# A change to a kernel

A Trainium2 kernel in raw Bass. Each change is traced through the code before it is run; then its result is given, and at the end why.

## The inputs

The reference program's inputs, by name, type and shape:

~~~text
L0_attn_x: float32 [4, 1024, 256]
L0_attn_wq: float32 [256, 256]
L0_attn_wk: float32 [256, 256]
L0_attn_wv: float32 [256, 256]
L0_attn_wo: float32 [256, 256]
L0_ffn_router_w: float32 [256, 8]
L0_ffn_router_b: float32 [8]
L0_ffn_w1: float32 [8, 256, 1024]
L0_ffn_b1: float32 [8, 1024]
L0_ffn_w2: float32 [8, 1024, 256]
L0_ffn_b2: float32 [8, 256]
L0_c: float32 [4, 256]
L0_wmod: float32 [256, 1536]
~~~

## The kernel

This version passes the check below. Parts that the changes do not touch are left out, as marked.

~~~python
from contextlib import ExitStack
import concourse.bass as bass
from concourse import mybir
ALU = mybir.AluOpType
ACT = mybir.ActivationFunctionType
AX = mybir.AxisListType
F32 = mybir.dt.float32
BF16 = mybir.dt.bfloat16
I32 = mybir.dt.int32
U32 = mybir.dt.uint32
P = 128
B, T, D = 4, 1024, 256
N = B * T
NT = T // P
NTALL = N // P
KD = D // P
NH, HD = 16, 16
HG = 4
NG = NH // HG
TOPK = 64
E, DFF, CAP = 8, 1024, 512
FO = DFF // P
CC = CAP // P
ROW = D + E
BIG = 1.0e30
TAKEN = -3.0e38
EPS = 1e-5
def build_kernel(nc, x, wq, wk, wv, wo, router_w, router_b, w1, b1, w2, b2, c, wmod, out):
    with ExitStack() as ctx:
        def sb(name, shape, dt=F32):
            return ctx.enter_context(nc.sbuf_tensor(name, shape, dt))
        def sem(name):
            return ctx.enter_context(nc.semaphore(name))
        out_rows = out.rearrange("b t d -> (b t) d")
        h_table = nc.dram_tensor("h_table", [N, ROW], F32, kind="Internal").ap()
        gb_table = nc.dram_tensor("gb_table", [B, D], F32, kind="Internal").ap()
        ps = ctx.enter_context(nc.psum_tensor("ps", [P, 8, 512], F32))
# ... lines 38 to 40 left out
        ones_f = sb("ones_f", [P, P])
# ... lines 42 to 51 left out
        bad_f = sb("bad_f", [1, 1], I32)
        probs = sb("probs", [P, NTALL, E])
# ... lines 54 to 59 stand in the diff
        wo_nat = sba("wo_nat", [P, KD, D])
        half_neg = sba("half_neg", [P, NT])
        w_t = sba("w_t", [P, KD, 3 * D])
        wo_t = sba("wo_t", [P, KD, D])
        mod_t = sba("mod_t", [P, 6, KD, B])
        mod_b = sba("mod_b", [P, 6, KD])
# ... lines 66 to 72 stand in the diff
        out_v = out.rearrange("b (n p) d -> b p n d", p=P)
        h_v = h_table.rearrange("(b n p) d -> b p n d", b=B, p=P)
        fst = ExitStack()
        def sf(name, shape, dt=F32):
            return fst.enter_context(nc.sbuf_tensor(name, shape, dt))
# ... lines 78 to 83 left out
        mv2 = sf("mv2", [P, NT, 2])
        var_e2 = sf("var_e2", [P, NT])
        rstd2 = sf("rstd2", [P, NT])
        y_mx = sf("y_mx", [P, 2, NT, 3 * NH])
        y_cnt = sf("y_cnt", [P, NT])
        y_ext = sf("y_ext", [P, 3])
        y_hi = sf("y_hi", [P, 1])
        y_lo = sf("y_lo", [P, 1])
        y_most = sf("y_most", [P, 1])
        y_abs1 = sf("y_abs", [P, 3 * NH, HD])
        y_val1 = sf("y_val", [P, 3 * NH, HD])
# ... lines 95 to 101 stand in the diff
        vv = sf("vv", [P, 2, NT, NH, HD + 1])
        k_st = sf("k_st", [P, 2, NT, HG, 2, HD])
        q_st = sf("q_st", [P, 2, NT, HG, 2, HD])
        o_tok = sf("o_tok", [P, NT, NH, HD])
# ... lines 106 to 126 left out
        n_lo = sf("n_lo", [P, 1])
        z_lo = sf("z_lo", [P, 4, HG])
        good = sf("good", [P, 5])
# ... lines 130 to 140 left out
        bc = sf("bc", [P, 2 * D])
        logit = sf("logit", [P, NT, E])
        l_max = sf("l_max", [P, NT])
# ... lines 144 to 157 left out
        f_const, f_ones = sem("f_const"), sem("f_ones")
        f_x, f_xr, f_xfree = (sem(n) for n in ("f_x", "f_xr", "f_xfree"))
        f_var, f_rstd, f_xhat, f_hT, f_yev, f_one, f_keep, f_cnt = (sem(n) for n in (
            "f_var", "f_rstd", "f_xhat", "f_hT", "f_yev", "f_one", "f_keep", "f_cnt"))
        f_full = [sem(f"f_full{i}") for i in range(3)]
        f_free = [sem(f"f_free{i}") for i in range(3)]
        f_mfull, f_mfree, f_stage = sem("f_mfull"), sem("f_mfree"), sem("f_stage")
        f_kp, f_cnr, f_uq, f_wk, f_pv, f_O, f_osb = (sem(n) for n in (
            "f_kp", "f_cnr", "f_uq", "f_wk", "f_pv", "f_O", "f_osb"))
# ... lines 167 to 172 stand in the diff
        f_pr, f_out, f_var2, f_rstd2 = (sem(n) for n in ("f_pr", "f_out", "f_var2", "f_rstd2"))
        UNITS = (((1, 128, 384), (3, 384, 128)), ((0, 0, 512),), ((2, 256, 256), (6, 768, 256)), ((4, 512, 512),),
                 ((0, 512, 512),), ((1, 512, 512),), ((2, 512, 512),), ((3, 512, 512),), ((5, 640, 384), (7, 896, 128)))
        NU = len(UNITS)
        GA = B * NG
# ... lines 178 to 186 left out
        def heads(g):
            return slice(HG * g, HG * g + HG)
        def p_of(gi, u):
            return p_buf[:, (NU * gi + u) % PB]
        def y_of(b, t):
            if b == 0 and t % 2:
                return y_abs2, y_val2, y_one2[:, :, :]
# ... lines 194 to 199 stand in the diff
        def staged(kind, n):
            if n == 0:
                return 1 + (kind[0] == "Q") + 2 * int(kind[1])
            return 2 * n + 3 + (kind[0] == "Q")
        with nc.Block() as blk:
            @blk.tensor
            def _(pe):
# ... lines 207 to 210 left out
                def m_begin(k):
                    i = m_at[k] = len(m_at)
                    if i:
                        pe.wait_ge(f_mfree, i)
                def m_drained(k):
                    pe.wait_ge(f_mfree, m_at[k] + 1)
                def turn_c():
# ... lines 218 to 222 left out
                    m.then_inc(f_mfull, 1)
# ... lines 224 to 229 left out
                def first_mod():
# ... lines 231 to 233 left out
                    mod_cols(ps[:, 7, :], 0, 2).then_inc(f_mfull, 1)
# ... lines 235 to 277 left out
                def rows(kind, n):
# ... lines 279 to 286 left out
                    m.then_inc(f_mfull, 1)
                def zero_rank(n):
# ... lines 289 to 293 left out
                    pe.matmul(o, identb[:, :], back[:, :], start=False, stop=True).then_inc(f_mfull, 1)
                def own_key(n):
# ... lines 296 to 299 left out
                    m.then_inc(f_mfull, 1)
                def lost(n):
# ... lines 302 to 307 left out
                    m.then_inc(f_mfull, 1)
                def scores(gi, u):
# ... lines 310 to 319 left out
                    lo = 0
# ... lines 321 to 393 left out
                def turn_back(gi, c):
# ... lines 395 to 398 left out
                    m.then_inc(f_mfull, 1)
                def weights_o(b):
                    m_begin(("WO", b))
                    pe.wait_ge(f_woga, b + 1)
                    for k in range(KD):
                        for h in range(KD):
                            m = pe.transpose(ps[:, 7, k * D + h * P:k * D + (h + 1) * P], wo_ga[:, h, k * P:(k + 1) * P], ident[:, :])
                    m.then_inc(f_mfull, 1)
                def spread_mod(b):
                    m_begin(("BC", b))
                    pe.matmul(ps[:, 7, :], pick_b[:, :], mod_rows[:, 0:2 * D], start=True, stop=True).then_inc(f_mfull, 1)
                def turn_o(b, half):
                    u = ("OT", b, half)
                    begin(u)
                    pe.wait_ge(f_otok, 2 * b + half + 1)
                    for t in range(4 * half, 4 * half + 4):
                        for k in range(KD):
                            m = pe.transpose(buf(u)[:, k, (t % 4) * P:(t % 4 + 1) * P],
                                             o_tok[:, t].rearrange("p h d -> p (h d)")[:, k * P:(k + 1) * P], ident[:, :])
                    m.then_inc(full_of(u)[0], 1)
                def project_o(b, half):
                    u = ("P", b, half)
                    begin(u)
                    pe.wait_ge(*free_of(("OT", b, half)))
                    m_drained(("WO", b))
                    for t in range(4 * half, 4 * half + 4):
                        for k in range(KD):
                            m = pe.matmul(buf(u)[:, (t % 4) // 2, (t % 2) * D:(t % 2 + 1) * D], o_t[:, k, t * P:(t + 1) * P],
                                          wo_t[:, k, :], start=k == 0, stop=k == KD - 1)
                    m.then_inc(full_of(u)[0], 1)
                def turn_h(b, half):
                    u = ("HT", b, half)
                    begin(u)
                    for t in range(4 * half, 4 * half + 4):
                        pe.wait_ge(f_h2, NT * b + t + 1)
# ... lines 434 to 449 stand in the diff
                turn_w(0)
# ... lines 451 to 464 left out
                for gi in range(GA):
                    b, g = divmod(gi, NG)
                    n = gi + 1
                    more, pre, post = n < GA, b + 1 < B, b > 0
# ... lines 469 to 471 left out
                    if gi:
# ... lines 473 to 478 stand in the diff
                        pv(gi - 1, 8)
# ... lines 480 to 500 left out
                    if g == 0 and post:
                        turn_o(b - 1, 0)
# ... lines 503 to 505 left out
                    pv(gi, 3)
                    pv_late(gi)
                    if g == 0 and post:
# ... lines 509 to 523 stand in the diff
                        zero_rank(n)
                    pv(gi, 5)
                    if g == 0 and pre:
# ... lines 527 to 532 stand in the diff
                    pv(gi, 6)
                    if g == 0 and post:
# ... lines 535 to 558 stand in the diff
                    if b or half:
                        sp.wait_ge(f_xfree, 2 * b + half)
                    sp.dma_start(x_in[:, :, :], x_v[b, :, 4 * half:4 * half + 4]).then_inc(f_x, 16)
                def load_res(b):
                    if b:
                        sp.wait_ge(f_hout, 16 * b)
                    sp.dma_start(xr[:, :, 0:D], x_v[b]).then_inc(f_xr, 16)
                def store(b):
                    sp.wait_ge(f_x2, b + 1)
                    sp.dma_start(out_v[b], xr[:, :, 0:D]).then_inc(f_out, 16)
                def store_h(b):
                    sp.wait_ge(f_pr, b + 1)
                    sp.dma_start(h_v[b], xr[:, :, :]).then_inc(f_hout, 16)
                sp.dma_start(c_sb, c).then_inc(s_cload, 16)
                sp.dma_start(xr[:, 0:4, 0:D], x_v[0, :, 0:4]).then_inc(f_x0[0], 16)
# ... lines 574 to 577 left out
                sp.dma_start(xr[:, 4:8, 0:D], x_v[0, :, 4:8]).then_inc(f_x0[1], 16)
# ... lines 579 to 585 stand in the diff
                load_x(1, 1)
                load_x(2, 0)
                store(0)
                load_x(2, 1)
                load_x(3, 0)
                store_h(0)
                load_res(1)
                store(1)
                load_x(3, 1)
                store_h(1)
                load_res(2)
# ... lines 597 to 607 stand in the diff
                    ts = slice(4 * half, 4 * half + 4)
# ... lines 609 to 617 stand in the diff
                    pool.wait_ge(*free_of(("Y", b, t)))
# ... lines 619 to 621 left out
                    pool.tensor_tensor(qk[:, t], y_val[:, 0:2 * NH], y_one[:, 0:2 * NH], ALU.mult)
                    pool.tensor_tensor(vv[:, b % 2, t, :, 0:HD], y_val[:, 2 * NH:3 * NH], y_one[:, 2 * NH:3 * NH], ALU.mult)
                    pool.drain().then_inc(f_keep, 1)
                pool.memset(ident[:, :], 0.0)
                pool.memset(half_neg[:, :], -0.5)
# ... lines 627 to 630 left out
                pool.memset(ones_f[:, :], 1.0)
# ... lines 632 to 662 left out
                for h in range(HG):
                    lo = 32 * h
                    pool.affine_select(part_r[:, lo + HD:lo + 32], part_r[:, lo + HD:lo + 32], [[-1, HD]],
                                       ALU.not_equal, 1.0, base=-lo, channel_multiplier=1)
                    pool.affine_select(part_r[:, lo:lo + HD], part_r[:, lo:lo + HD], [[-1, HD]],
                                       ALU.not_equal, 1.0, base=-lo - HD, channel_multiplier=1)
# ... lines 669 to 679 left out
                for b in range(B):
# ... lines 681 to 694 stand in the diff
                    act.wait_ge(*full_of(("WT", i)))
# ... lines 696 to 708 left out
                def stage_half(half):
                    act.wait_ge(f_keep, 4 * half + 4)
                    ts = slice(4 * half, 4 * half + 4)
# ... lines 712 to 740 left out
                def rows(kind, n):
                    act.wait_ge(f_mfull, m_at[kind, n] + 1)
                    lo = 512 * int(kind[1])
# ... lines 744 to 746 left out
                    act.activation(out_r, ps[:, 7, :], ACT.Relu, scale=sgn[:, :]).then_inc(f_mfree, 1)
                def exps(gi, u):
# ... lines 749 to 751 left out
                    for a in range(2):
                        w = ("S", gi, u, a)
                        act.wait_ge(*full_of(w))
                        act.activation(p_of(gi, u)[:, 2 * a:2 * a + 2, :], buf(w), ACT.Exp, scale=0.25).then_inc(free_of(w)[0], 1)
                def out_bank(gi, c):
                    i = 2 * gi + c
                    act.wait_ge(f_O, i + 1)
                    if i:
                        act.wait_ge(f_mfull, m_at["O", (i - 1) // 2, (i - 1) % 2] + 1)
                    act.activation(o_sb[:, :], ps[:, 6, :], ACT.Copy).then_inc(f_osb, 1)
                def evict_t(kind, b, half):
# ... lines 763 to 771 stand in the diff
                take_w(0)
# ... lines 773 to 788 left out
                for gi in range(GA):
                    b, g = divmod(gi, NG)
                    n = gi + 1
                    more, pre, post = n < GA, b + 1 < B, b > 0
# ... lines 793 to 822 left out
                    if g == 0 and post:
                        evict_t("OT", b - 1, 0)
# ... lines 825 to 827 left out
                    if g == 0 and post:
                        evict_t("OT", b - 1, 1)
# ... lines 830 to 839 stand in the diff
                    exps(gi, 7)
                    if tiles:
                        count_kept(b + 1, t0 + 2)
                        evict_y(b + 1, t0 + 3)
# ... lines 844 to 857 stand in the diff
                    dve.wait_ge(f_mfull, m_at[k] + 1)
                def constants():
# ... lines 860 to 866 left out
                    dve.tensor_reduce(sgn[:, :], ident[:, :].rearrange("p (h s d) -> p s h d", s=2, d=HD)[:, 0], AX.XY, ALU.add)
# ... lines 868 to 887 left out
                def take_c():
                    m_full(("C",))
                    dve.tensor_copy(c_t[:, :, :], ps[:, 7, 0:KD * B].rearrange("p (k b) -> p k b", k=KD)).then_inc(f_mfree, 1)
                    dve.drain().then_inc(f_ct, 1)
                def take_first_mod():
# ... lines 893 to 895 left out
                    dve.tensor_scalar(mod_t[:, 1, :, :].rearrange("p k b -> p (k b)"), ps[:, 7, n:2 * n], 1.0, None,
                                      ALU.add).then_inc(f_mfree, 1)
# ... lines 898 to 913 left out
                def first_half_keys():
                    dve.wait_ge(f_mfree, m_at["K0", 0] + 1)
# ... lines 916 to 929 left out
                def first_half_queries():
                    dve.wait_ge(f_mfree, m_at["Q0", 0] + 1)
# ... lines 932 to 936 left out
                def second_half_keys():
                    dve.wait_ge(f_mfree, m_at["K1", 0] + 1)
# ... lines 939 to 951 left out
                def second_half_queries():
                    dve.wait_ge(f_mfree, m_at["Q1", 0] + 1)
# ... lines 954 to 957 left out
                def norm_stats(b, half):
# ... lines 959 to 962 left out
                    ts = slice(4 * half, 4 * half + 4)
# ... lines 964 to 969 left out
                    dve.tensor_scalar(var_e[:, ts], mv[:, ts, 1], EPS, None, ALU.add).then_inc(f_var, 1)
                def normalize(b, half):
                    dve.wait_ge(f_rstd, 2 * b + half + 1)
                    for t in range(4 * half, 4 * half + 4):
                        dve.tensor_scalar(x_in[:, t % 4, :], x_in[:, t % 4, :] if b else xr[:, t, 0:D], mv[:, t, 0:1], rstd[:, t:t + 1],
                                          ALU.subtract, ALU.mult).then_inc(f_xhat, 1)
                def modulate(b, half):
# ... lines 977 to 985 left out
                    dve.nop().then_inc(f_hT, 1)
                    dve.nop().then_inc(f_xfree, 1)
# ... lines 988 to 1009 left out
                def key_counts(n):
                    kx = kd[:, n % 2, :]
                    dve.wait_ge(f_mfree, m_at["K1", n] + 1)
# ... lines 1013 to 1029 left out
                def queries(n):
                    par = n % 2
                    dve.wait_ge(f_mfree, m_at["Q1", n] + 1)
# ... lines 1033 to 1036 left out
                def zero_rank(n):
                    m_full(("G", n))
                    dve.tensor_scalar(z_rank[:, :], ps[:, 7, 0:P], 15872.0, 2.0 ** -6, ALU.add, ALU.max).then_inc(f_mfree, 1)
                    dve.drain()
                    with nc.allow_low_precision("compared with half-integers of seven bits"):
                        dve.reciprocal(wk_r[:, :], z_rank[:, :]).then_inc(f_wk, 1)
                def losers(n):
# ... lines 1044 to 1049 left out
                    m.then_inc(f_mfree, 1)
                def negatives(n):
                    m_full(("W", n))
                    dve.tensor_tensor(neg_in[:, :, :], ps[:, 7, :].rearrange("p (h t) -> p h t", h=HG),
                                      thr_w[:, :].unsqueeze(1).to_broadcast([P, HG, P]), ALU.is_ge).then_inc(f_mfree, 1)
# ... lines 1055 to 1060 left out
                def out_rows_of(gi, c):
# ... lines 1062 to 1066 left out
                    dve.tensor_tensor(o_tok[:, 4 * c:4 * c + 4, heads(gi % NG), :], o4[:, :, :, 0:HD],
                                      o_inv[:, :, :].unsqueeze(3).to_broadcast([P, 4, HG, HD]), ALU.mult).then_inc(f_mfree, 1)
                    if gi % NG == NG - 1:
                        dve.drain().then_inc(f_otok, 1)
                def gate_weights(b):
                    if b == 0:
                        dve.wait_ge(s_ld, 16 * 3)
                    dve.tensor_copy(pick_b[:, :], ident[0:B, b:b + 1].to_broadcast([B, P]))
                    for k in range(KD):
                        dve.tensor_scalar(wo_ga[:, k, :], wo_nat[:, k, :], mod_t[:, 2, k, b:b + 1], None, ALU.mult)
                    dve.drain().then_inc(f_woga, 1)
                def take_weights(b):
                    m_full(("WO", b))
                    dve.tensor_copy(wo_t[:, :, :], ps[:, 7, :].rearrange("p (k d) -> p k d", k=KD)).then_inc(f_mfree, 1)
                def take_mod(b):
                    m_full(("BC", b))
                    dve.tensor_copy(bc[:, :], ps[:, 7, :]).then_inc(f_mfree, 1)
                def residual(b, half):
                    u = ("P", b, half)
                    if half == 0 and b:
                        dve.wait_ge(f_xr, 16 * b)
                    dve.wait_ge(*full_of(u))
# ... lines 1089 to 1104 stand in the diff
                        dve.wait_ge(f_out, 16 * (b + 1))
                    ts = range(4 * half, 4 * half + 4)
                    for t in ts:
                        h = xr[:, t, 0:D]
                        dve.scalar_tensor_tensor(h, h, mv2[:, t, 0:1], bc[:, D:2 * D], ALU.subtract, ALU.mult)
                    dve.drain()
# ... lines 1111 to 1135 stand in the diff
                normalize(0, 0)
                take_first_mod()
# ... lines 1138 to 1154 left out
                for gi in range(GA):
                    b, g = divmod(gi, NG)
                    n = gi + 1
                    more, pre, post = n < GA, b + 1 < B, b > 0
                    tiles = pre and g in (1, 2)
                    t0 = 4 * (g - 1)
# ... lines 1161 to 1166 stand in the diff
                        router_constants()
                        feature_limits(0)
                        finish_mod()
                    if tiles:
# ... lines 1171 to 1177 stand in the diff
                    if more:
                        key_counts(n)
                    if g == 0 and pre:
                        normalize(b + 1, 0)
                    if tiles:
# ... lines 1183 to 1189 stand in the diff
                    if more:
                        keys(n)
                    if tiles:
                        one_feature(b + 1, t0 + 2)
# ... lines 1194 to 1199 stand in the diff
                        residual(b - 1, 0)
                    if more:
# ... lines 1202 to 1211 left out
                        losers(n)
                    if g == 0 and post:
# ... lines 1214 to 1248 stand in the diff
            return gen.enter_context(nc.sbuf_tensor("gen_" + name, shape, dt))
        x_in = sg("x_in", [P, NT, D])
# ... lines 1251 to 1256 left out
        y_abs = sg("y_abs", [P, 2, 3 * NH, HD])
        y_val = sg("y_val", [P, 2, 3 * NH, HD])
        y_max = sg("y_max", [P, 3 * NH])
        y_eq = sg("y_eq", [P, 3 * NH, HD], BF16)
        y_ord = sg("y_ord", [P, 3 * NH, HD], BF16)
        y_first = sg("y_first", [P, 3 * NH], BF16)
        y_one = sg("y_one", [P, 2, 3 * NH, HD], BF16)
# ... lines 1264 to 1278 left out
        o_t = sg("o_t", [P, 2, KD, P])
        x2 = sg("x2", [P, NT, D])
        bc = sg("bc", [P, 2 * D])
        h2p = sg("h2p", [P, NT, ROW])
        logit = sg("logit", [P, NT, E])
        l_max = sg("l_max", [P, NT])
        wo_ga = sg("wo_ga", [P, KD, D])
        causal = sg("causal", [P, 15 * P])
        s_causal = sem("s_causal")
        s_x, s_xr = sem("s_x"), sem("s_xr")
        s_x_free, s_xr_free = sem("s_x_free"), sem("s_xr_free")
        s_var, s_rstd = sem("s_var"), sem("s_rstd")
        s_xhat, s_xT, s_hT, s_qkv = sem("s_xhat"), sem("s_xT"), sem("s_hT"), sem("s_qkv")
        s_yev, s_one, s_keep = sem("s_yev"), sem("s_one"), sem("s_keep")
        s_stage, s_rT, s_rows, s_qt = sem("s_stage"), sem("s_rT"), sem("s_rows"), sem("s_qt")
        s_S, s_m, s_p, s_pk, s_pT, s_pts, s_O = (sem(n) for n in
                                                ("s_S", "s_m", "s_p", "s_pk", "s_pT", "s_pts", "s_O"))
        s_otok, s_oT, s_oev, s_Y, s_x2 = (sem(n) for n in ("s_otok", "s_oT", "s_oev", "s_Y", "s_x2"))
        s_woga, s_woT, s_bc = (sem(n) for n in ("s_woga", "s_woT", "s_bc"))
        s_h2, s_h2T, s_h2ev, s_log, s_lm, s_lexp = (sem(n) for n in
                                                    ("s_h2", "s_h2T", "s_h2ev", "s_log", "s_lm", "s_lexp"))
        s_pr, s_out, s_var2, s_rstd2 = (sem(n) for n in ("s_pr", "s_out", "s_var2", "s_rstd2"))
        with nc.Block() as blk:
            @blk.sync
# ... lines 1303 to 1308 stand in the diff
                        sp.wait_ge(s_xr_free, NT * b + 1)
                        sp.dma_start(x_res[:, :, :], x_v[bass.ds(b, 1)].rearrange("o p n d -> (o p) n d")).then_inc(s_xr, 16)
                        sp.wait_ge(s_x2, b + 1)
                        sp.dma_start(out_v[bass.ds(b, 1)].rearrange("o p n d -> (o p) n d"), x2[:, :, :]).then_inc(s_out, 16)
                        sp.wait_ge(s_pr, b + 1)
                        sp.dma_start(h_v[bass.ds(b, 1)].rearrange("o p n d -> (o p) n d"), h2p[:, :, :]).then_inc(s_out, 16)
                    sp.wait_ge(s_out, 32 * B)
                sp.nop()
            @blk.gpsimd
            def _(pool):
                general = pool.value_load(bad_f[0:1, 0:1])
# ... lines 1320 to 1341 left out
            def _(act):
                general = act.value_load(bad_f[0:1, 0:1])
                with act.If(general == 1):
                    with act.Fori(0, B) as b:
# ... lines 1346 to 1376 left out
                        act.activation(logit[:, :, :], logit[:, :, :], ACT.Exp).then_inc(s_lexp, 1)
                act.nop()
            @blk.tensor
            def _(pe):
                general = pe.value_load(bad_f[0:1, 0:1])
                with pe.If(general == 1):
                    with pe.Fori(0, B) as b:
# ... lines 1384 to 1434 left out
                        def turn_o(t):
                            if t == 0:
                                pe.wait_ge(s_otok, b + 2)
                            if t >= 2:
                                pe.wait_ge(s_oev, NT * b + t - 1)
                            for k in range(KD):
                                m = pe.transpose(ps[:, t % 2, k * P:(k + 1) * P],
                                                 o_tok[:, t].rearrange("p h d -> p (h d)")[:, k * P:(k + 1) * P], ident[:, :])
                            m.then_inc(s_oT, 1)
                        turn_o(0)
                        for t in range(NT):
# ... lines 1446 to 1450 left out
                            for k in range(KD):
                                m = pe.matmul(ps[:, 2 + t % 2, 0:D], o_t[:, t % 2, k, :], wo_t[:, k, :],
                                              start=k == 0, stop=k == KD - 1)
                            m.then_inc(s_Y, 1)
                        def turn_h(t):
                            pe.wait_ge(s_h2, NT * b + t + 1)
                            if t >= 2:
                                pe.wait_ge(s_h2ev, NT * b + t - 1)
                            for k in range(KD):
                                m = pe.transpose(ps[:, 4 + t % 2, k * P:(k + 1) * P], h2p[:, t, k * P:(k + 1) * P], ident[:, :])
                            m.then_inc(s_h2T, 1)
                        turn_h(0)
                        for t in range(NT):
                            if t + 1 < NT:
                                turn_h(t + 1)
                            pe.wait_ge(s_h2ev, NT * b + t + 1)
# ... lines 1467 to 1473 stand in the diff
            def _(dve):
                general = dve.value_load(bad_f[0:1, 0:1])
                with dve.If(general == 1):
# ... lines 1477 to 1480 left out
                    with dve.Fori(0, B) as b:
                        dve.tensor_copy(mod_b[:, :, :], mod_t[:, :, :, bass.ds(b, 1)].rearrange("p j k o -> p j (k o)"))
                        dve.tensor_copy(pick_b[:, :], ident[0:B, bass.ds(b, 1)].to_broadcast([B, P]))
# ... lines 1484 to 1501 left out
                        for t in range(NT):
                            dve.tensor_scalar(x_in[:, t, :], x_in[:, t, :], mv[:, t, 0:1], rstd[:, t:t + 1],
                                              ALU.subtract, ALU.mult).then_inc(s_xhat, 1)
# ... lines 1505 to 1530 left out
                        with dve.Fori(0, NG) as g:
                            gi = b * NG + g
                            hs = bass.ds(g * HG, HG)
# ... lines 1534 to 1593 left out
                        lg = ps[:, 6, 0:NT * E].rearrange("p (n e) -> p n e", e=E)
# ... lines 1595 to 1648 left out
        s_gT, s_gq, s_cnt, s_tot = sem("s_gT"), sem("s_gq"), sem("s_cnt"), sem("s_tot")
        s_held, s_off, s_sel, s_slT, s_oh, s_ids, s_idx = (sem(n) for n in (
            "s_held", "s_off", "s_sel", "s_slT", "s_oh", "s_ids", "s_idx"))
        s_b1in, s_b, s_b1T, s_b1 = sem("s_b1in"), sem("s_b"), sem("s_b1T"), sem("s_b1")
        s_w12 = [sem(f"s_w12_{i}") for i in range(WB)]
        s_g = [sem(f"s_g{e}") for e in range(E)]
        s_sc = sem("s_sc")
        s_tT, s_tt, s_L1, s_h1, s_L2, s_L2free, s_ctr = (sem(n) for n in (
            "s_tT", "s_tt", "s_L1", "s_h1", "s_L2", "s_L2free", "s_ctr"))
        L1_BANKS = (2, 3, 6)
        with nc.Block() as blk:
            @blk.sync
            def _(sp):
# ... lines 1662 to 1666 left out
                sp.dma_start(b2_sb[:, :, :].rearrange("p e d -> p (e d)"),
                             b2.rearrange("(o e) d -> o (e d)", o=1).to_broadcast([P, E * D])).then_inc(s_b, 16)
                sp.dma_start(gb_sb[:, :, :].rearrange("p b d -> p (b d)"),
                             gb_table.rearrange("(o b) d -> o (b d)", o=1).to_broadcast([P, B * D])).then_inc(s_b, 16)
# ... lines 1671 to 1676 left out
            def _(pool):
                def gather(e):
                    pool.wait_ge(s_idx, e + 1)
                    pool.tensor_tensor(stand_p[:, :], ones_f[:, 0:1], ones_f[:, 0:1], ALU.add)
# ... lines 1681 to 1684 left out
                def scatter(e):
                    if e:
                        pool.wait_ge(s_sc, 16 * CC * e)
                    for k in range(CC):
                        pool.wait_ge(s_ctr, CC * e + k + 1)
                        pool.tensor_tensor(stand_p[:, :], ones_f[:, 0:1], ones_f[:, 0:1], ALU.add)
# ... lines 1691 to 1696 stand in the diff
                    scatter(e)
# ... lines 1698 to 1928 left out
~~~

## The check

Each version is built for the chip and then run in the instruction-level simulator with its race detector on. The run must end, and the outputs must be finite and agree with the reference within bounds. A version can fail by a data race, a semaphore race, a deadlock, NaN or inf, wrong values, a read of memory that it has not written, or a refusal by the build. The simulator fills memory that was never written with NaN and refuses most reads of bytes that still belong to an earlier tile. The race detector takes semaphore waits and drains, with what follows from them, as order. Queue order serves between TensorE's matmuls and transposes, except in the row-tile case below; on another engine it does not order a compute instruction's write after an earlier compute instruction's read, whatever the distance. It also counts as data races, when nothing orders them, two engines on one PSUM bank and 32-partition quadrant, reads included; two matmuls from different row tiles of one tiling mode into one bank and quadrant; and two Pool instructions in which different Q7 cores both read or both write the same 16 partitions, the cores being counted from each operand's start partition. A wait on an engine's compute instruction covers its earlier compute instructions. Most reads of SBUF or PSUM bytes last written under another tensor's name are refused, padding included.

## Change 1, to the kernel above

~~~diff
--- before.py
+++ after.py
@@ -54,6 +54,7 @@
         ids = sb("ids", [P, E, CC], U32)
         of_b = sb("of_b", [P, E, CC, B])
         b1_t = sb("b1_t", [P, E * FO])
+        xr = sb("xr", [P, NT, ROW])
         att = ExitStack()
         def sba(name, shape, dt=F32):
             return att.enter_context(nc.sbuf_tensor(name, shape, dt))
@@ -66,7 +67,7 @@
         mod_rows = sba("mod_rows", [B, 3 * D])
         pick_b = sba("pick_b", [B, P])
         rw_sb = sba("rw_sb", [P, KD, E])
-        rb_sb = sba("rb_sb", [1, E])
+        rb_sb = sba("rb_sb", [P, E])
         s_const, s_cload, s_mload, s_wload = sem("s_const"), sem("s_cload"), sem("s_mload"), [sem(f"s_wload{i}") for i in range(3)]
         s_ld, s_tab, s_mload2 = sem("s_ld"), sem("s_tab"), sem("s_mload2")
         x_v = x.rearrange("b (n p) d -> b p n d", p=P)
@@ -95,7 +96,6 @@
         y_one1 = sf("y_one", [P, 3 * NH, HD], BF16)
         y_one2 = sf("y_one2", [P, 3 * NH, HD], BF16)
         x_in = sf("x_in", [P, 4, D])
-        xr = sf("xr", [P, NT, ROW])
         h_t = sf("h_t", [P, KD, 512])
         o_t = sf("o_t", [P, KD, T])
         qk = sf("qk", [P, NT, 2 * NH, HD])
@@ -167,6 +167,7 @@
         f_otok, f_x2, f_woga, f_h2, f_hev, f_lm, f_lexp = (sem(n) for n in (
             "f_otok", "f_x2", "f_woga", "f_h2", "f_hev", "f_lm", "f_lexp"))
         f_good, f_goods, f_flag, f_hout = (sem(n) for n in ("f_good", "f_goods", "f_flag", "f_hout"))
+        f_outl = [sem("f_outl0"), sem("f_outl1")]
         f_csig, f_ct, f_mod01, f_mraw, f_mod = (sem(n) for n in ("f_csig", "f_ct", "f_mod01", "f_mraw", "f_mod"))
         f_x0 = [sem("f_x0_0"), sem("f_x0_1")]
         f_cexp, f_wt, f_n0 = sem("f_cexp"), sem("f_wt"), sem("f_n0")
@@ -194,6 +195,13 @@
             return y_abs1[:, :, :], y_val1[:, :, :], y_one1[:, :, :]
         def h_of(b, half):
             return h_t2 if b == 0 and half else h_t[:, :, :]
+        LAST = B - 1
+        def norm_group(b):
+            return 1 if b == LAST - 1 else 3
+        def halves(b):
+            return ((0,), (1,)) if b == LAST else ((0, 1),)
+        def tiles_of(hs):
+            return range(4 * hs[0], 4 * hs[-1] + 4)
         def y_turn(b, t):
             i = NT * b + t
             return i if b else i - 1
@@ -434,16 +442,19 @@
                         for k in range(KD):
                             m = pe.transpose(buf(u)[:, k, (t % 4) * P:(t % 4 + 1) * P], xr[:, t, k * P:(k + 1) * P], ident[:, :])
                     m.then_inc(full_of(u)[0], 1)
-                def logits(b):
-                    m_begin(("L", b))
-                    for t in range(NT):
+                def logits(b, hs):
+                    m_begin(("L", b, hs))
+                    for t in tiles_of(hs):
                         if t % 4 == 0:
                             pe.wait_ge(*free_of(("HT", b, t // 4)))
                         lo = ps[:, 7, t * E:(t + 1) * E]
                         for k in range(KD):
-                            pe.matmul(lo, o_t[:, k, t * P:(t + 1) * P], rw_sb[:, k, :], start=k == 0, stop=False)
-                        m = pe.matmul(lo, ones_f[0:1, :], rb_sb[:, :], start=False, stop=True)
+                            m = pe.matmul(lo, o_t[:, k, t * P:(t + 1) * P], rw_sb[:, k, :], start=k == 0, stop=k == KD - 1)
                     m.then_inc(f_mfull, 1)
+                def flags():
+                    m_begin(("F",))
+                    pe.wait_ge(f_good, 1)
+                    pe.matmul(ps[0:1, 7, 0:5], ones_f[:, 0:1], good[:, :], start=True, stop=True).then_inc(f_mfull, 1)
                 turn_c()
                 first_mod()
                 turn_x(0, 0)
@@ -473,6 +484,8 @@
                         pv(gi - 1, 7)
                     if g == 0 and post:
                         weights_o(b - 1)
+                    if gi == GA - 1:
+                        weights_o(b)
                     scores(gi, 1)
                     chosen(gi, 0, 0)
                     if gi:
@@ -509,15 +522,17 @@
                         turn_o(b - 1, 1)
                     if tiles:
                         project(b + 1, t0 + 2)
-                    if g == 3 and post:
+                    if post and g == norm_group(b - 1):
                         turn_h(b - 1, 0)
                     scores(gi, 6)
                     turn_back(gi, 0)
                     pv(gi, 4)
+                    if gi == GA - 1:
+                        spread_mod(b)
                     if g == 0 and post:
                         spread_mod(b - 1)
                         project_o(b - 1, 0)
-                    if g == 3 and post:
+                    if post and g == norm_group(b - 1):
                         turn_h(b - 1, 1)
                     scores(gi, 7)
                     if more:
@@ -527,6 +542,8 @@
                         turn_x(b + 1, 0)
                     if tiles:
                         project(b + 1, t0 + 3)
+                    if gi == GA - 1:
+                        turn_o(b, 0)
                     scores(gi, 8)
                     if more:
                         own_key(n)
@@ -535,24 +552,22 @@
                         project_o(b - 1, 1)
                     if g == 1 and pre:
                         turn_x(b + 1, 1)
-                    if g == 3 and post:
-                        logits(b - 1)
+                    if post and g == norm_group(b - 1):
+                        logits(b - 1, (0, 1))
+                    if gi == GA - 1:
+                        project_o(b, 0)
                     if more:
                         lost(n)
                 pv(GA - 1, 7)
                 pv(GA - 1, 8)
-                weights_o(B - 1)
                 turn_back(GA - 1, 1)
-                spread_mod(B - 1)
-                turn_o(B - 1, 0)
-                turn_o(B - 1, 1)
-                project_o(B - 1, 0)
-                project_o(B - 1, 1)
-                turn_h(B - 1, 0)
-                turn_h(B - 1, 1)
-                logits(B - 1)
-                pe.wait_ge(f_good, 1)
-                pe.matmul(ps[0:1, 7, 0:5], ones_f[:, 0:1], good[:, :], start=True, stop=True).then_inc(f_goods, 1)
+                turn_o(LAST, 1)
+                turn_h(LAST, 0)
+                project_o(LAST, 1)
+                logits(LAST, (0,))
+                flags()
+                turn_h(LAST, 1)
+                logits(LAST, (1,))
             @blk.sync
             def _(sp):
                 def load_x(b, half):
@@ -579,7 +594,7 @@
                 sp.dma_start(wmod_sb[:, :, 2 * D:6 * D], wm[:, :, 2 * D:6 * D]).then_inc(s_mload2, 16)
                 sp.dma_start(wo_nat[:, :, :], wo.rearrange("(k p) c -> p k c", p=P)).then_inc(s_ld, 16)
                 sp.dma_start(rw_sb[:, :, :], router_w.rearrange("(k p) e -> p k e", p=P)).then_inc(s_ld, 16)
-                sp.dma_start(rb_sb[:, :], router_b.rearrange("(o e) -> o e", o=1)).then_inc(s_ld, 16)
+                sp.dma_start(rb_sb[:, :], router_b.rearrange("(o e) -> o e", o=1).to_broadcast([P, E])).then_inc(s_ld, 16)
                 load_x(1, 0)
                 sp.wait_ge(f_mod, 1)
                 sp.dma_start(gb_table, mod_rows[:, 2 * D:3 * D]).then_inc(s_tab, 16)
@@ -597,11 +612,15 @@
                 store(2)
                 store_h(2)
                 load_res(3)
-                store(3)
-                store_h(3)
+                for half in range(2):
+                    ts = slice(4 * half, 4 * half + 4)
+                    sp.wait_ge(f_x2, LAST + half + 1)
+                    sp.dma_start(out_v[LAST][:, ts], xr[:, ts, 0:D]).then_inc(f_outl[half], 16)
+                for half in range(2):
+                    ts = slice(4 * half, 4 * half + 4)
+                    sp.wait_ge(f_pr, LAST + half + 1)
+                    sp.dma_start(h_v[LAST][:, ts], xr[:, ts, :]).then_inc(f_hout, 16)
                 sp.wait_ge(s_tab, 16)
-                sp.wait_ge(f_out, 16 * B)
-                sp.wait_ge(f_hout, 16 * B)
             @blk.gpsimd
             def _(pool):
                 def first_rstd(b, half):
@@ -609,9 +628,10 @@
                     pool.wait_ge(f_var, 2 * b + half + 1)
                     pool.tensor_tensor(rstd[:, ts], var_e[:, ts], half_neg[:, ts], ALU.pow)
                     pool.drain().then_inc(f_rstd, 1)
-                def second_rstd(b):
-                    pool.wait_ge(f_var2, b + 1)
-                    pool.tensor_tensor(rstd2[:, :], var_e2[:, :], half_neg[:, :], ALU.pow)
+                def second_rstd(b, hs):
+                    ts = slice(4 * hs[0], 4 * hs[-1] + 4)
+                    pool.wait_ge(f_var2, b + 1 + (b == LAST) * hs[-1])
+                    pool.tensor_tensor(rstd2[:, ts], var_e2[:, ts], half_neg[:, ts], ALU.pow)
                     pool.drain().then_inc(f_rstd2, 1)
                 def keep(b, t):
                     pool.wait_ge(f_one, NT * b + t + 1)
@@ -681,14 +701,15 @@
                     if b + 1 < B:
                         first_rstd(b + 1, 0)
                     if b:
-                        second_rstd(b - 1)
+                        second_rstd(b - 1, (0, 1))
                     if b + 1 < B:
                         for t in range(2):
                             keep(b + 1, t)
                         first_rstd(b + 1, 1)
                         for t in range(2, NT):
                             keep(b + 1, t)
-                second_rstd(B - 1)
+                for hs in halves(LAST):
+                    second_rstd(LAST, hs)
             @blk.scalar
             def _(act):
                 def take_w(i):
@@ -763,9 +784,10 @@
                     u = (kind, b, half)
                     act.wait_ge(*full_of(u))
                     act.activation(o_t[:, :, 512 * half:512 * half + 512], buf(u), ACT.Copy).then_inc(free_of(u)[0], 1)
-                def router_exp(b):
-                    act.wait_ge(f_lm, b + 1)
-                    act.activation(logit[:, :, :], logit[:, :, :], ACT.Exp).then_inc(f_lexp, 1)
+                def router_exp(b, hs):
+                    ts = slice(4 * hs[0], 4 * hs[-1] + 4)
+                    act.wait_ge(f_lm, b + 1 + (b == LAST) * hs[-1])
+                    act.activation(logit[:, ts, :], logit[:, ts, :], ACT.Exp).then_inc(f_lexp, 1)
                 act.wait_ge(s_cload, 16)
                 act.activation(c_sig, c_sb, ACT.Exp, scale=-1.0)
                 act.drain().then_inc(f_cexp, 1)
@@ -830,10 +852,10 @@
                     if tiles:
                         count_kept(b + 1, t0 + 1)
                         evict_y(b + 1, t0 + 2)
-                    if g == 3 and post:
+                    if post and g == norm_group(b - 1):
                         evict_t("HT", b - 1, 0)
                     exps(gi, 6)
-                    if g == 3 and post:
+                    if post and g == norm_group(b - 1):
                         evict_t("HT", b - 1, 1)
                     if g == 3 and more:
                         stage(gi + 2)
@@ -844,14 +866,15 @@
                     exps(gi, 8)
                     if tiles:
                         count_kept(b + 1, t0 + 3)
-                    if g == 3 and post:
-                        router_exp(b - 1)
+                    if post and g == norm_group(b - 1):
+                        router_exp(b - 1, (0, 1))
+                evict_t("OT", LAST, 0)
                 out_bank(GA - 1, 1)
-                evict_t("OT", B - 1, 0)
-                evict_t("OT", B - 1, 1)
-                evict_t("HT", B - 1, 0)
-                evict_t("HT", B - 1, 1)
-                router_exp(B - 1)
+                evict_t("OT", LAST, 1)
+                evict_t("HT", LAST, 0)
+                router_exp(LAST, (0,))
+                evict_t("HT", LAST, 1)
+                router_exp(LAST, (1,))
             @blk.vector
             def _(dve):
                 def m_full(k):
@@ -1089,16 +1112,29 @@
                     x4 = xr[:, 4 * half:4 * half + 4, 0:D]
                     dve.tensor_tensor(x4, buf(u).rearrange("p a (t d) -> p (a t) d", d=D), x4, ALU.add).then_inc(free_of(u)[0], 1)
                     dve.drain()
-                    if half:
+                    if half or b == LAST:
                         dve.nop().then_inc(f_x2, 1)
                     for t in range(4 * half, 4 * half + 4):
                         dve.bn_stats(st2[:, t, :], xr[:, t, 0:D])
                     dve.drain()
                     for t in range(4 * half, 4 * half + 4):
                         dve.bn_aggr(mv2[:, t, :], st2[:, t, :])
-                    if half:
+                    if half or b == LAST:
+                        ts = slice(4 * half * (b == LAST), 4 * half + 4)
                         dve.drain()
-                        dve.tensor_scalar(var_e2[:, :], mv2[:, :, 1], EPS, None, ALU.add).then_inc(f_var2, 1)
+                        dve.tensor_scalar(var_e2[:, ts], mv2[:, ts, 1], EPS, None, ALU.add).then_inc(f_var2, 1)
+                def last_center(half):
+                    dve.drain()
+                    for t in range(4):
+                        dve.scalar_tensor_tensor(x_in[:, t, :], xr[:, 4 * half + t, 0:D], mv2[:, 4 * half + t, 0:1], bc[:, D:2 * D],
+                                                 ALU.subtract, ALU.mult)
+                def last_norm(half):
+                    dve.wait_ge(f_rstd2, LAST + 1 + half)
+                    dve.wait_ge(f_outl[half], 16)
+                    dve.drain()
+                    for t in range(4 * half, 4 * half + 4):
+                        dve.scalar_tensor_tensor(xr[:, t, 0:D], x_in[:, t % 4, :], rstd2[:, t:t + 1], bc[:, 0:D],
+                                                 ALU.mult, ALU.add).then_inc(f_h2, 1)
                 def second_norm(b, half):
                     if half == 0:
                         dve.wait_ge(f_rstd2, b + 1)
@@ -1111,25 +1147,45 @@
                     for t in ts:
                         h = xr[:, t, 0:D]
                         dve.scalar_tensor_tensor(h, h, rstd2[:, t:t + 1], bc[:, 0:D], ALU.mult, ALU.add).then_inc(f_h2, 1)
-                def router_max(b):
-                    m_full(("L", b))
-                    lg = ps[:, 7, 0:NT * E].rearrange("p (n e) -> p n e", e=E)
-                    dve.tensor_reduce(l_max[:, :], lg, AX.X, ALU.max)
-                    dve.drain()
-                    dve.tensor_tensor(logit[:, :, :], lg, l_max[:, :].unsqueeze(2).to_broadcast([P, NT, E]), ALU.subtract)
+                def router_max(b, hs):
+                    m_full(("L", b, hs))
+                    ts = slice(4 * hs[0], 4 * hs[-1] + 4)
+                    n = len(tiles_of(hs))
+                    lg = ps[:, 7, ts.start * E:ts.stop * E].rearrange("p (n e) -> p n e", e=E)
+                    dve.tensor_tensor(logit[:, ts, :], lg, rb_sb[:, :].unsqueeze(1).to_broadcast([P, n, E]), ALU.add).then_inc(f_mfree, 1)
+                    dve.drain()
+                    dve.tensor_reduce(l_max[:, ts], logit[:, ts, :], AX.X, ALU.max)
+                    dve.drain()
+                    dve.tensor_tensor(logit[:, ts, :], logit[:, ts, :], l_max[:, ts].unsqueeze(2).to_broadcast([P, n, E]),
+                                      ALU.subtract)
                     dve.drain().then_inc(f_lm, 1)
-                    dve.nop().then_inc(f_mfree, 1)
-                def router_share(b):
-                    dve.wait_ge(f_lexp, b + 1)
-                    dve.tensor_reduce(l_max[:, :], logit[:, :, :], AX.X, ALU.add)
-                    dve.drain()
-                    dve.reciprocal(l_max[:, :], l_max[:, :])
-                    dve.drain()
-                    dve.tensor_tensor(xr[:, :, D:ROW], logit[:, :, :], l_max[:, :].unsqueeze(2).to_broadcast([P, NT, E]),
+                def router_share(b, hs):
+                    ts = slice(4 * hs[0], 4 * hs[-1] + 4)
+                    n = len(tiles_of(hs))
+                    dve.wait_ge(f_lexp, b + 1 + (b == LAST) * hs[-1])
+                    dve.tensor_reduce(l_max[:, ts], logit[:, ts, :], AX.X, ALU.add)
+                    dve.drain()
+                    dve.reciprocal(l_max[:, ts], l_max[:, ts])
+                    dve.drain()
+                    dve.tensor_tensor(xr[:, ts, D:ROW], logit[:, ts, :], l_max[:, ts].unsqueeze(2).to_broadcast([P, n, E]),
                                       ALU.mult)
-                    dve.drain()
-                    dve.tensor_copy(probs[:, b * NT:b * NT + NT, :], xr[:, :, D:ROW])
+                    dve.tensor_tensor(probs[:, b * NT + ts.start:b * NT + ts.stop, :], logit[:, ts, :],
+                                      l_max[:, ts].unsqueeze(2).to_broadcast([P, n, E]), ALU.mult)
                     dve.drain().then_inc(f_pr, 1)
+                def good_rows():
+                    dve.tensor_reduce(y_ext[:, 0:1], z_lo[:, :, :], AX.XY, ALU.min)
+                    dve.drain()
+                    dve.tensor_scalar(good[:, 0:1], n_lo[:, :], 0.25, None, ALU.is_ge)
+                    dve.tensor_scalar(good[:, 1:2], y_hi[:, :], 1e12, None, ALU.is_le)
+                    dve.tensor_scalar(good[:, 2:3], y_lo[:, :], 1e-12, None, ALU.is_ge)
+                    dve.tensor_scalar(good[:, 3:4], y_ext[:, 0:1], 1e-30, None, ALU.is_ge)
+                    dve.tensor_scalar(good[:, 4:5], y_most[:, :], 3.0 * NH, None, ALU.is_le)
+                    dve.drain().then_inc(f_good, 1)
+                def flag():
+                    m_full(("F",))
+                    dve.tensor_reduce(good[0:1, 0:1], ps[0:1, 7, 0:5], AX.X, ALU.add).then_inc(f_mfree, 1)
+                    dve.drain()
+                    dve.tensor_scalar(bad_f[:, :], good[0:1, 0:1], 5.0 * P, None, ALU.is_lt)
                 silu()
                 norm_stats(0, 0)
                 take_c()
@@ -1161,6 +1217,9 @@
                     if g == 0 and post:
                         gate_weights(b - 1)
                         take_weights(b - 1)
+                    if gi == GA - 1:
+                        gate_weights(b)
+                        take_weights(b)
                     mask(gi, 0, 0)
                     mask(gi, 0, 1)
                     if gi == 0:
@@ -1171,7 +1230,7 @@
                         one_feature(b + 1, t0)
                     if g == 0 and pre:
                         norm_stats(b + 1, 0)
-                    if g == 3 and post:
+                    if post and g == norm_group(b - 1):
                         second_norm(b - 1, 0)
                     if gi:
                         out_rows_of(gi - 1, 1)
@@ -1183,7 +1242,7 @@
                         one_feature(b + 1, t0 + 1)
                     mask(gi, 1, 0)
                     mask(gi, 1, 1)
-                    if g == 3 and post:
+                    if post and g == norm_group(b - 1):
                         second_norm(b - 1, 1)
                     if g == 1 and pre:
                         norm_stats(b + 1, 1)
@@ -1194,6 +1253,8 @@
                     out_rows_of(gi, 0)
                     if g == 0 and post:
                         take_mod(b - 1)
+                    if gi == GA - 1:
+                        take_mod(b)
                     if more:
                         queries(n)
                     if g == 0 and post:
@@ -1214,35 +1275,25 @@
                         residual(b - 1, 1)
                     if g == 1 and pre:
                         modulate(b + 1, 1)
-                    if g == 3 and post:
-                        router_max(b - 1)
+                    if post and g == norm_group(b - 1):
+                        router_max(b - 1, (0, 1))
                     if more:
                         negatives(n)
-                    if g == 3 and post:
-                        router_share(b - 1)
-                gate_weights(B - 1)
-                take_weights(B - 1)
+                    if post and g == norm_group(b - 1):
+                        router_share(b - 1, (0, 1))
+                residual(LAST, 0)
+                last_center(0)
                 out_rows_of(GA - 1, 1)
-                take_mod(B - 1)
-                residual(B - 1, 0)
-                residual(B - 1, 1)
-                second_norm(B - 1, 0)
-                second_norm(B - 1, 1)
-                router_max(B - 1)
-                router_share(B - 1)
-                dve.tensor_reduce(y_ext[:, 0:1], z_lo[:, :, :], AX.XY, ALU.min)
-                dve.drain()
-                dve.tensor_scalar(good[:, 0:1], n_lo[:, :], 0.25, None, ALU.is_ge)
-                dve.tensor_scalar(good[:, 1:2], y_hi[:, :], 1e12, None, ALU.is_le)
-                dve.tensor_scalar(good[:, 2:3], y_lo[:, :], 1e-12, None, ALU.is_ge)
-                dve.tensor_scalar(good[:, 3:4], y_ext[:, 0:1], 1e-30, None, ALU.is_ge)
-                dve.tensor_scalar(good[:, 4:5], y_most[:, :], 3.0 * NH, None, ALU.is_le)
-                dve.drain().then_inc(f_good, 1)
-                dve.wait_ge(f_goods, 1)
-                dve.tensor_reduce(good[0:1, 0:1], ps[0:1, 7, 0:5], AX.X, ALU.add)
-                dve.drain()
-                dve.tensor_scalar(bad_f[:, :], good[0:1, 0:1], 5.0 * P, None, ALU.is_lt)
-                dve.drain().then_inc(f_flag, 1)
+                last_norm(0)
+                good_rows()
+                residual(LAST, 1)
+                last_center(1)
+                router_max(LAST, (0,))
+                flag()
+                router_share(LAST, (0,))
+                last_norm(1)
+                router_max(LAST, (1,))
+                router_share(LAST, (1,))
         fst.close()
         gen = ExitStack()
         def sg(name, shape, dt=F32):
@@ -1303,6 +1354,10 @@
             def _(sp):
                 general = sp.value_load(bad_f[0:1, 0:1])
                 with sp.If(general == 1):
+                    sp.wait_ge(f_out, 16 * LAST)
+                    sp.wait_ge(f_outl[0], 16)
+                    sp.wait_ge(f_outl[1], 16)
+                    sp.wait_ge(f_hout, 16 * (B + 1))
                     with sp.Fori(0, B) as b:
                         sp.wait_ge(s_x_free, b + 1)
                         sp.dma_start(x_in[:, :, :], x_v[bass.ds(b, 1)].rearrange("o p n d -> (o p) n d")).then_inc(s_x, 16)
@@ -1467,7 +1522,7 @@
                             lo = ps[:, 6, t * E:(t + 1) * E]
                             for k in range(KD):
                                 pe.matmul(lo, h_t[:, t % 2, k, :], rw_sb[:, k, :], start=k == 0, stop=False)
-                            m = pe.matmul(lo, ones_f[0:1, :], rb_sb[:, :], start=False, stop=True)
+                            m = pe.matmul(lo, ones_f[0:1, :], rb_sb[0:1, :], start=False, stop=True)
                         m.then_inc(s_log, 1)
                 pe.nop()
             @blk.vector
@@ -1691,6 +1746,10 @@
                         pool.drain()
                         pool.indirect_dma_start(out_rows, bass.IndirectOffsetOnAxis(ids[:, e, k:k + 1], 0),
                                                 ctr[:, e % 2, k, :], None, compute_op=ALU.add).then_inc(s_sc, 16)
+                pool.wait_ge(f_out, 16 * LAST)
+                pool.wait_ge(f_outl[0], 16)
+                pool.wait_ge(f_outl[1], 16)
+                pool.wait_ge(f_hout, 16 * (B + 1))
                 for e in range(4):
                     gather(e)
                 for e in range(E):
~~~

### Trace

1. Inventory, in diff order.
- `xr` (8·264·4 = 8448 bytes per partition) moves from `fst` to the kernel-wide scope.
- `rb_sb` becomes `[P, E]`.
- `f_outl` adds two semaphores.
- `norm_group`, `halves`, `tiles_of` are helpers.
- PE: `logits(b, hs)` drops the bias matmul. `flags()` uses bank 7. The last batch's WO, BC, OT0, P0 move into gi = 15. Batch 2's HT/L move to g = 1. The tail is reordered.
- SP: `router_b` is broadcast, the last stores are halved, and the closing `f_out`/`f_hout` waits go.
- Pool: `second_rstd` by half.
- ACT: `router_exp` by half, evictions reordered.
- DVE: `residual` split for LAST; `last_center`, `last_norm`, `good_rows`, `flag` are new; `router_max`/`router_share` by half; `f_flag` gone.
- General path: SP waits, and `rb_sb[0:1]`. Expert block: Pool waits.

2. Space. Attention holds the same `xr` bytes as before. The general and expert phases gain 8448 bytes; their totals rest on left-out allocations, so no sum can be formed. `rb_sb` costs 32 bytes either way, since a tensor of fewer partitions reserves its bytes on all of them.

3. Does anything read DRAM or reuse bytes before the stores land? `f_out` gets 16 for b = 0, 1, 2, so 48 = `16 * LAST`. `f_hout` gets 48 plus two halves, 80 = `16 * (B + 1)`. Pool waits for both and for both `f_outl` before the first `gather` and any `scatter`; SP in the general path waits before its loop. Each shared count is its full total, so the partial-increment mixing the Trainium skill's DMA page warns of cannot satisfy it. The in-flight stores read only `xr`, which no printed general-path line writes and whose bytes are no longer released by `fst.close()`. `s_tab` is still waited for.

4. Half counters. `f_x2`, `f_var2`, `f_rstd2`, `f_pr`, `f_lm`, `f_lexp` reach 3 after batches 0–2, then 4 and 5. SP waits `LAST + half + 1` = 4, 5. Pool waits `b + 1 + (b == LAST) * hs[-1]` = 4, 5, and ACT and DVE the same. For b < 3, `ts` in `residual` at half 1 is 0:8; for LAST it is 0:4, then 4:8. All agree.

5. Batch 2 normalised at g = 1 of b = 3 (gi = 13). `residual(2, 1)` ran at gi = 12, so `f_x2` = 3, store(2) and `f_rstd2` = 3 can follow. PE issues HT0, scores 6, HT1, scores 7; ACT takes HT0, exps 6, HT1, exps 7. Same order. L precedes W on PE, `router_max` precedes `negatives` on DVE. `store_h(2)` then permits `load_res(3)`, and `residual(LAST, 0)` waits `f_xr` 48.

6. Are `bc`, `wo_t`, `wo_ga`, `pick_b` free at gi = 15? `second_norm(2)` finished with `bc` at gi = 13, and drains lie between. Project_o(2) was the last reader of `wo_t`, covered by `residual(2, 1)`. The old `wo_ga` and `pick_b` reads are covered by `m_full` of WO 2 and BC 2. PE puts WO before scores 1 and BC after turn_back(15, 0); DVE takes weights at the start and mod after `out_rows_of(15, 0)`. Bank 7's turns match.

7. Could the early turn_o(3, 0) deadlock? It waits `f_otok` 7, raised by `out_rows_of(15, 0)`, whose transpose is already issued. With three rotating buffers: OT0 takes j, scores 8 takes j+1 and j+2, P0 takes j. P0 waits for ACT's OT0 eviction, behind exps 8, whose scores precede P0. `pv(15, 7)` and `pv(15, 8)` then run, out_bank(15, 1) follows OT0 on ACT, and DVE's `residual(LAST, 0)` needs only P0 and `f_xr` 48. No cycle appears in the printed order.

8. Tail. PE: OT1, HT0, P1, L0, F, HT1, L1. DVE: `out_rows_of(15, 1)` gives `f_otok` 8, `last_norm(0)` gives `f_h2` 28 for HT0, `residual(LAST, 1)` consumes P1, then L0, F, share 0, `last_norm(1)` gives 32 for HT1, L1. ACT: OT1, HT0, exp 0, HT1, exp 1. `f_good` is raised before P1 is consumed. Every wait points backwards.

9. `o_t`. HT0 overwrites columns 0:512 after P0 read them, since its transpose follows P0 on PE. P1 reads 512:1024, and HT1's transpose follows P1. L0 waits for HT0's eviction. Closed by those full/free waits.

10. `x_in` reuse: `last_center(0)` writes four tiles; the last loads into it and transposes out of it were consumed for batch 3 by gi = 9 (the deciding modulate lines are left out, though `f_xfree` is raised there by DVE). `last_norm(0)` reads after a drain. `last_center(1)` opens with `dve.drain()` before overwriting those tiles. The drain also orders `bn_aggr` before `mv2` is read.

11. `xr` against the stores: `last_norm(half)` waits `f_outl[half]`, one semaphore per half. SP issues out half 1 before h half 0, but out half 1 needs only `residual(LAST, 1)`, which does not depend on h half 0. H half 0 waits `f_pr` 4, raised by a drain after both its writers; the later `last_norm(1)` touches tiles 4:8.

12. Router. `router_max` reads PSUM once with an SBUF bias, which is legal for VectorE, and frees bank 7 on that instruction; later steps use `logit` with drains. `rb_sb` is the third `s_ld` load, and `gate_weights(0)` waits 48 on DVE. Every tile's accumulation closes before the next `start`, so cleared bits elsewhere in the bank do no harm. Math stays the same: bias, maximum, exp, share. `probs` repeats the product rather than copying; its inputs are drained.

13. Flag. `good_rows` follows `out_rows_of(15, 1)`, which ends in a drain, so `z_lo` is final. `flag` waits F before overwriting `good`. `bad_f` has no drain of its own, but `router_share` drains follow before the block ends. Does removing `f_flag` starve a waiter? The printed openings of the next block go straight to `value_load`; none waits on it.

14. Old general use: `rb_sb[0:1, :]` keeps K = 1 with `ones_f[0:1, :]`, so shapes match.

15. Weighing. No fault follows from the printed lines. The riskiest new access is `last_norm` writing `xr` while the output store reads it, closed by `dve.wait_ge(f_outl[half], 16)`; next is the gather of `h_table`, closed by `pool.wait_ge(f_hout, 16 * (B + 1))`. What remains is the unseen space total of later phases. The forecast is a pass.

Verdict before the run: it passes the check (chance of passing: 83 in 100).

### Result

The version passed the check. It also gave the right result on a Trainium2 chip.

## Why change 1 passed

A near version deadlocked:

~~~text
DeadlockException: Deadlock detected!
simulate(): machine quiescent with 10 timeline(s) still parked — deadlock:
  Core 0: DVE waits for PE, PE waits for DVE.
  The program has branches, so an instruction said to be still to come may never run.
  Core 0: DVE is stuck at I-8771 (TensorTensor, kernel.py:1087): f_mfull (Sem128) is 155 and must be >= 156. PE I-5372 (Matmult, kernel.py:406) would add 1, but comes 4 instructions after I-5368, where PE is stuck; 4 more instructions would add to it.
[cut]
~~~

From that version to this one:

~~~diff
--- before.py
+++ after.py
@@ -521,6 +521,4 @@
                     if g == 0 and post:
                         turn_o(b - 1, 1)
-                    if gi == GA - 1:
-                        spread_mod(b)
                     if tiles:
                         project(b + 1, t0 + 2)
@@ -530,4 +528,6 @@
                     turn_back(gi, 0)
                     pv(gi, 4)
+                    if gi == GA - 1:
+                        spread_mod(b)
                     if g == 0 and post:
                         spread_mod(b - 1)
~~~

The easiest break is the last head group, gi = 15, where batch 3's output projection now starts inside the loop. Bank 7 is handed over in strict turns: `m_begin` waits `pe.wait_ge(f_mfree, i)`, so a turn starts only after every earlier turn has been read. The vector engine must therefore consume the turns in the order TensorE issues them. It runs `out_rows_of(gi, 0)` first and `take_mod(b)` second. Here TensorE issues `turn_back(gi, 0)`, `pv(gi, 4)`, then `spread_mod(b)`: the same order.

The near version issued `spread_mod(b)` before `turn_back(gi, 0)`. `turn_back` then needed the `f_mfree` increment of `take_mod`, while `take_mod` stood behind `out_rows_of`, which needed `turn_back`'s `f_mfull`. The message fits: DVE waits for `f_mfull` 156 at 155, and PE I-5372, which would add it, comes 4 instructions after I-5368, where PE is stuck. The likely pair is `out_rows_of(15, 0)` and `turn_back(15, 0)`; the message gives no function names. The rule comes from the code's turn counting, and the message shows the cycle.

The half-batch stores are kept safe by `dve.wait_ge(f_outl[half], 16)`, and the table reads by `pool.wait_ge(f_hout, 16 * (B + 1))`. Variants without those waits were not run.

The trace in hindsight. Step 6 decided it: it matched `spread_mod` after `turn_back(15, 0)` with `take_mod` after `out_rows_of(15, 0)`, the order the near version broke. It closed this briefly, with "Bank 7's turns match", without naming the cycle that the other order makes. The recounts hold: 48 and 80 on the store semaphores, 4 and 5 on the half counters, `f_otok` 7 and 8, `f_h2` 28 and 32, and 8448 bytes for `xr`. Step 2 left the later phases' space open; the pass settles that the build fits. Step 10 rested partly on left-out `modulate` lines, and step 13 on unseen writers of `z_lo`; the checker found no fault in either. The general path's execution is not shown by the printed result.

To carry over. When a producer call on a bank shared by numbered turns is moved within its engine's stream, list that bank's turns in producer order and in consumer order around the move; in a one-at-a-time handshake such as `m_begin`, a swapped pair that one engine consumes deadlocks.
